# A change to a kernel

A Trainium2 kernel in raw Bass. Each change is traced through the code before it is run; then its result is given, and at the end why.

## The inputs

The reference program's inputs, by name, type and shape:

~~~text
x: float32 [32, 32, 128]
ctx_1024: float32 [32, 257, 128]
mask_BxSxS2_ik0: int32 [32, 32, 257]
mask_Bx1x1xS2_ik0: int32 [32, 1, 1, 257]
L0_xattn_Wq: float32 [128, 128]
L0_xattn_bq: float32 [128]
L0_xattn_Wk: float32 [128, 128]
L0_xattn_bk: float32 [128]
L0_xattn_Wv: float32 [128, 128]
L0_xattn_bv: float32 [128]
L0_xattn_Wo: float32 [128, 128]
L0_xattn_bo: float32 [128]
L0_attn_w_qkv: float32 [128, 384]
L0_attn_b_qkv: float32 [384]
L0_attn_w_proj: float32 [128, 128]
L0_attn_b_proj: float32 [128]
L0_ffn_ln_g: float32 [128]
L0_ffn_ln_b: float32 [128]
L0_ffn_abel_w: float32 [128, 128]
L0_ffn_abel_b: float32 [128]
L0_ffn_gate_w_moe: float32 [128, 8]
L0_ffn_gate_b_moe: float32 [8]
L0_ffn_w1: float32 [8, 128, 512]
L0_ffn_b1: float32 [8, 512]
L0_ffn_w2: float32 [8, 512, 128]
L0_ffn_b2: float32 [8, 128]
L0_ffn_gens: float32 [3, 128, 128]
L0_ffn_mix_w: float32 [256, 1]
L0_ffn_mix_b: float32 [1]
L1_xattn_Wq: float32 [128, 128]
L1_xattn_bq: float32 [128]
L1_xattn_Wk: float32 [128, 128]
L1_xattn_bk: float32 [128]
L1_xattn_Wv: float32 [128, 128]
L1_xattn_bv: float32 [128]
L1_xattn_Wo: float32 [128, 128]
L1_xattn_bo: float32 [128]
L1_attn_qK: float32 [128, 128]
L1_attn_qV: float32 [128, 128]
L1_attn_kK: float32 [128, 128]
L1_attn_kV: float32 [128, 128]
L1_attn_vK: float32 [128, 128]
L1_attn_vV: float32 [128, 128]
L1_attn_pK: float32 [128, 128]
L1_attn_pV: float32 [128, 128]
L1_attn_fK: float32 [512, 128]
L1_attn_fV: float32 [512, 128]
L1_ffn_router_w: float32 [8, 128]
L1_ffn_router_b: float32 [8]
L1_ffn_W: float32 [8, 128, 256]
L1_ffn_V: float32 [8, 128, 256]
L1_ffn_W_out: float32 [8, 256, 128]
~~~

## The kernel

This version passes the check below. Parts that the changes do not touch are left out, as marked.

~~~python
import concourse.bass as bass
from concourse import mybir
from contextlib import ExitStack
NB, NQ, NK, D = 32, 32, 257, 128
TOKENS = NB * NQ
P = 128
TILES = TOKENS // P
BPT = P // NQ
GROUPS = 2
TPG = TILES // GROUPS
GW = TPG * P
H, HD = 16, D // 16
HG = 4
HPG = H // HG
KC = NK // P
LAST = KC * P
NE, DF, DH = 8, 4 * D, 256
# ... lines 18 to 21 left out
def perceiver(nc, io, out_d):
    fp32, fp32r, i32, u32 = mybir.dt.float32, mybir.dt.float32r, mybir.dt.int32, mybir.dt.uint32
    ALU, ACT, AX = mybir.AluOpType, mybir.ActivationFunctionType, mybir.AxisListType.X
    ctx = ExitStack()
    with ctx:
        def sb(name, shape, dt=fp32):
            return ctx.enter_context(nc.sbuf_tensor(name, shape, dt))
# ... lines 29 to 33 left out
        in_stages.update({
            "scores": {"b": TILES, "c": GROUPS, "f3": TILES, "f": GROUPS, "fp": GROUPS, "ff": TILES},
            "max": {"b": TILES, "f3": GROUPS, "fp": GROUPS, "ff": TILES},
            "exp": {"b": TILES, "c": GROUPS, "f3": GROUPS, "f": GROUPS, "fp": GROUPS, "ff": TILES},
            "pT": {"b": TILES, "c": TILES, "f3": 3 * GROUPS, "f": TILES, "fp": GROUPS, "ff": TILES},
# ... lines 39 to 45 stand in the diff
            "x_bias": {st: GROUPS for st in "bce"}, "obT": {st: GROUPS for st in "ce"}, "projected": {st: GROUPS for st in "ce"},
            "x": {st: GROUPS for st in "cdef"}, "x_res": {st: GROUPS for st in "df"},
            "wT_p": {"m": 1, "b": 1, "d": 1, "f": 2, "g": 1}, "wT": {"m": 1, "b": 1, "d": 1, "f": 2, "g": 1},
# ... lines 49 to 57 left out
        def sem(name):
            name = stage_of(name)[1]
            if name not in sems:
                sems[name] = ctx.enter_context(nc.semaphore(name))
            return sems[name]
        def nth(name, n):
            stage, rest = stage_of(name)
            if stage is not None:
                stages = list(in_stages[rest])
                n = n + sum(in_stages[rest][st] for st in stages[:stages.index(stage)])
            return sem(name), n
# ... lines 69 to 71 left out
        hT = sb("hT", [P, TOKENS])
        qT = sb("qT", [P, TOKENS])
        kT = sb("kT", [P, TOKENS])
        oT = sb("oT", [P, TOKENS])
        aT = sb("aT", [P, TOKENS])
        r1 = sb("r1", [P, NB * KC * D])
        ctxT = sb("ctxT", [P, NB, NK])
        r3 = sb("r3", [P, 4096])
        r4 = sb("r4", [P, 4096])
        parts = sb("parts", [P, 4096])
        r6 = sb("r6", [P, 4096])
        ctx_last = sb("ctx_last", [NB, D])
        ident = sb("ident", [P, P])
        ones = sb("ones", [P, P])
        blk = sb("blk", [P, HG, HPG])
        head_mask = sb("head_mask", [P, HPG])
# ... lines 88 to 93 stand in the diff
        var_eps = sb("var_eps", [P, 2, TILES])
        rstd = sb("rstd", [P, 2, TILES])
        minus_half = sb("minus_half", [P, 2 * TILES])
# ... lines 97 to 101 left out
        w_qkv = sb("w_qkv", [P, 3 * D])
# ... lines 103 to 110 left out
        head_max = sb("head_max", [P, GROUPS, HG, TPG * HPG])
        head_sum = sb("head_sum", [P, GROUPS, HG, TPG * HPG])
        head_inv = sb("head_inv", [P, GROUPS, HG, TPG * HPG])
# ... lines 114 to 138 left out
        top8 = sb("top8", [P, TILES, 8])
        top_index = sb("top_index", [P, TILES, 8], u32)
        top_f = sb("top_f", [P, TILES, 2])
# ... lines 142 to 148 stand in the diff
        e_group = sb("e_group", [4 * HG, HG])
        e_last_in = sb("e_last_in", [P, 2, BPT * HG])
        e_v_last = sb("e_v_last", [BPT * HG, 2, D])
# ... lines 152 to 166 left out
        def group_bank(g, k):
            return bank[4 * g + k]
        def gx(t, g):
            return t[:, g * TPG:(g + 1) * TPG, :] if len(t.shape) == 3 else t[:, g * GW:(g + 1) * GW]
# ... lines 171 to 194 left out
        def link(eng, key, ins):
            eng.wait_ge(sem("step_" + key), mark(key, ins))
        def k_heads(g):
            return (r4 if g == 0 else r1)[:, 0:TPG * 512].rearrange("p (j b n) -> p j b n", j=TPG, b=BPT)
        def v_heads(g):
# ... lines 200 to 205 stand in the diff
            return r6[:, g * 2048:(g + 1) * 2048].rearrange("p (j a n) -> p j a n", j=TPG, a=HG)
        def b_probs(t):
            return r3[:, t * NK:(t + 1) * NK]
        def b_probsT(t):
            return r6[:, 1536 + t * LAST:1536 + (t + 1) * LAST]
        b_last = r6[:, 0:TILES * NB].rearrange("p (t b) -> p t b", t=TILES)
        b_lastT = r6[0:NB, 512:512 + TILES * P].rearrange("p (t n) -> p t n", t=TILES)
# ... lines 213 to 217 left out
        e_mask = [r6[:, i * BPT * NK:(i + 1) * BPT * NK].bitcast(i32).rearrange("p (b k) -> p b k", b=BPT) for i in range(2)]
        e_ctx = ring(r6, 2 * BPT * NK, LAST)
        e_probs = [(r3[:, b * HG * NK:(b + 1) * HG * NK] if b < 3 else r4[:, 0:HG * NK]).rearrange("p (g k) -> p g k", g=HG)
                   for b in range(BPT)]
        e_v = ring(kT, 0, LAST).rearrange("p b (c d) -> p b c d", c=KC)
        e_probsT = [r4[:, HG * NK + i * KC * 512:HG * NK + (i + 1) * KC * 512].rearrange("p (c g n) -> p c g n", c=KC, g=HG) for i in range(2)]
        e_inv_tok = aT[:, 0:2 * P].rearrange("p (s n) -> p s n", s=2)
        e_scaled = h[:, 0:2, :].rearrange("p s (h q) -> p s h q", h=HPG)
        F0 = 5 * BPT * NK
        w_v = r1[:, F0:F0 + 4 * D].rearrange("p (i d) -> p i d", i=4)
# ... lines 228 to 231 left out
        before = r1[:, G0:G0 + P]
# ... lines 233 to 235 left out
        def patterns(g):
            return r3[:, g * 2048:g * 2048 + 1536].rearrange("p (j i n) -> p j i n", j=TPG, i=3)
        def p_probs(g):
            return r3[:, g * 2048:g * 2048 + 512].rearrange("p (j n) -> p j n", j=TPG)
# ... lines 240 to 244 left out
        moe = kT[:, :].rearrange("p (t d) -> p t d", t=TILES)
        moeT = aT
        mixed = h
        def hidden(slot):
            return (r3 if slot == 0 else r4)[:, :].rearrange("p (c n) -> p c n", c=4)
        def nonabel_p(g, half):
            return bank[6 * g + half][:, 0:2 * (D + 1)].rearrange("p (j n) -> p j n", j=2)
        def x_part(part):
            return parts[:, part * TOKENS:(part + 1) * TOKENS]
        def w1_part(slot, part):
            at = 2 * TOKENS + (2 * slot + part) * DF
            return parts[:, at:at + DF]
# ... lines 257 to 266 left out
        def _(sp):
# ... lines 268 to 274 left out
            sp.dma_start(bo_row[:, :], io["L0_xattn_bo"].rearrange("(a n) -> a n", a=1).broadcast_to([P, D])).then_inc(sem("b_w_loaded"), 16)
# ... lines 276 to 281 left out
            sp.dma_start(w_qkv[:, :], io["L0_attn_w_qkv"]).then_inc(sem("c_w_loaded"), 16)
# ... lines 283 to 285 left out
            sp.dma_start(bproj_row[:, :], io["L0_attn_b_proj"].rearrange("(a n) -> a n", a=1).broadcast_to([P, D])).then_inc(sem("c_w_loaded"), 16)
# ... lines 287 to 297 left out
            ):
                sp.dma_start(dst, src).then_inc(sem("d_w_loaded"), 16)
# ... lines 300 to 303 left out
            sp.dma_start(bo1_row[:, :], io["L1_xattn_bo"].rearrange("(a n) -> a n", a=1).broadcast_to([P, D])).then_inc(sem("e_w_loaded"), 16)
            for i, name in enumerate(("qK", "kK", "vK")):
                sp.dma_start(w_b[:, i, :], io["L1_attn_" + name]).then_inc(sem("f_w_loaded"), 16)
            sp.dma_start(router_row[:, :], io["L1_ffn_router_b"].rearrange("(a n) -> a n", a=1).broadcast_to([P, NE])).then_inc(sem("g_w_loaded"), 16)
            sp.wait_ge(sem("b_av"), TILES)
            sp.dma_start(router_rows[:, :], io["L1_ffn_router_w"]).then_inc(sem("g_w_loaded"), 16)
            for i, name in enumerate(("qV", "kV", "vV", "pV")):
                sp.dma_start(w_v[:, i, :], io["L1_attn_" + name]).then_inc(sem("f_w_loaded"), 16)
# ... lines 312 to 325 left out
            def load_mask(t, slot):
                src = io["mask_Bx1x1xS2_ik0"].rearrange("b a c k -> (a c) (b k)")[:, bass.ds(t * BPT * NK, BPT * NK)]
                sp.dma_start(r6[:, slot * BPT * NK:(slot + 1) * BPT * NK].bitcast(i32),
                             src.broadcast_to([P, BPT * NK])).then_inc(sem(f"e_mask_loaded{slot}"), 16)
# ... lines 330 to 360 left out
            mh = minus_half[:, 0:n * TPG].rearrange("p (n t) -> p n t", n=n)
            nc.gpsimd.tensor_tensor(rstd[:, 0:n, sl], var_eps[:, 0:n, sl], mh, ALU.pow).then_inc(sem(ph + "_rstd"), 1)
        def pool_add_row(gp, ph, g, row, loaded):
# ... lines 364 to 378 stand in the diff
                tile = src[:, g * GW + j * P:g * GW + (j + 1) * P].rearrange("p (b k) -> p b k", b=BPT)
                i = nc.scalar.activation(v_in(g)[:, j, :, :].rearrange("p b (h k) -> p b h k", h=HPG),
# ... lines 381 to 386 stand in the diff
                i = nc.gpsimd.tensor_copy(dst, head_inv[:, g, :, j * HPG:(j + 1) * HPG].unsqueeze(3).broadcast_to([P, HG, HPG, HD]))
            i.then_inc(sem(ph + "_inv_tok"), 1)
        def pool_split_w1(gp, ph, e, slot):
            loads, ups = (16, 8) if ph == "d" else (32, 4)
            w, high, low = w1[:, slot, :], w1_part(slot, 0), w1_part(slot, 1)
            if not (isinstance(e, int) and e < 2):
                gp.wait_ge(*nth(ph + "_up", ups * (e - 1)))
            wait_alone(gp, ph + f"_w1_loaded{slot}", loads // 2 * (e - slot) + loads)
            nc.gpsimd.tensor_copy(high.bitcast(fp32r), w).then_inc(sem(ph + "_w1_high"), 1)
            gp.wait_ge(*nth(ph + "_w1_high", e + 1))
            nc.gpsimd.tensor_tensor(low.bitcast(fp32r), w, high, ALU.subtract).then_inc(sem(ph + "_w1_split"), 1)
        def pool_split_other_w1(gp, ph):
            with gp.Fori(1, NE // 2) as pair_of_experts:
                for slot in range(2):
                    pool_split_w1(gp, ph, 2 * pair_of_experts + slot, slot)
        @block.gpsimd
        def _(gp):
            nc.gpsimd.memset(minus_half[:, :], -0.5)
            nc.gpsimd.memset(ident[:, :], 0.0)
# ... lines 406 to 411 left out
            link(gp, "g", nc.gpsimd.memset(last_mask[:, :, :], 1.0))
            def keep(t, pattern, base, chan, fill, op=ALU.is_ge):
                link(gp, "g", nc.gpsimd.affine_select(out=t, in_=t, compare_op=op, fill=fill, base=base,
                                                      pattern=pattern, channel_multiplier=chan))
            keep(ident[:, :], [[-1, P]], 0, 1, 1.0, ALU.not_equal)
            keep(blk[:, :, :], [[-NQ, HG], [-HD, HPG]], 0, 1, 0.0)
            keep(blk[:, :, :], [[NQ, HG], [HD, HPG]], HD - 1, -1, 0.0)
            keep(v_mask[:, :, :, :], [[0, HG], [-NQ, HPG], [0, HD]], 0, 1, 0.0)
            keep(v_mask[:, :, :, :], [[0, HG], [NQ, HPG], [0, HD]], NQ - 1, -1, 0.0)
# ... lines 421 to 425 left out
            link(gp, "g", nc.gpsimd.iota(iota_i[:, :], pattern=[[1, NE]], base=0, channel_multiplier=0))
# ... lines 427 to 432 left out
            link(gp, "g", nc.gpsimd.memset(before[:, :], 1.0))
            nc.gpsimd.affine_select(out=before[:, :], in_=before[:, :], compare_op=ALU.is_ge, fill=0.0, base=-1,
                                    pattern=[[1, P]], channel_multiplier=-1).then_inc(sem("g_before"), 1)
            for g in range(GROUPS):
# ... lines 437 to 444 stand in the diff
                pool_rstd(gp, "d", g, 2)
            for g in range(GROUPS):
                gp.wait_ge(*nth("d_normed", g + 1))
                nc.gpsimd.tensor_tensor(gx(x, g), gx(x, g), gx(res, g), ALU.add).then_inc(sem("d_x_res"), 1)
            for g in range(GROUPS):
                gp.wait_ge(*nth("d_x_res", g + 1))
                gp.wait_ge(sem("d_abel"), g + 1)
                nc.gpsimd.tensor_tensor(gx(x, g), gx(x, g), gx(abel, g), ALU.add).then_inc(sem("d_x_abel"), 1)
            pool_split_other_w1(gp, "d")
            def prepare_keys(t, slot, b):
# ... lines 455 to 459 left out
                if b == 0:
                    nc.gpsimd.tensor_copy(e_last_in[:, slot, :].rearrange("p (b g) -> p b g", b=BPT),
                                          ctxT[:, bass.ds(BPT * t, BPT), LAST:NK].broadcast_to([P, BPT, HG]))
                nc.gpsimd.tensor_copy(e_ctx[:, b, :], ctxT[:, bass.ds(BPT * t + b, 1), 0:LAST].rearrange("p a k -> p (a k)")).then_inc(sem("e_prep"), 1)
            def prepare_queries(t, slot, b):
                nc.gpsimd.tensor_tensor(e_q[:, b, :].rearrange("p (h q) -> p h q", h=HPG),
                                        qT[:, bass.ds(t * P + b * NQ, NQ)].unsqueeze(1).broadcast_to([P, HPG, NQ]),
                                        head_mask[:, :].unsqueeze(2).broadcast_to([P, HPG, NQ]), ALU.mult).then_inc(sem("e_q"), 1)
            def pool_step(t, slot, b):
                gp.wait_ge(sem("e_exp"), BPT * t + (b + 1))
                nc.gpsimd.tensor_tensor(e_p_last[:, b, b * HG:(b + 1) * HG], e_probs[b][:, :, LAST:NK].rearrange("p g a -> p (g a)"),
                                        ones[:, 0:HG], ALU.mult).then_inc(sem("e_p_last"), 1)
                gp.wait_ge(sem("e_inv"), BPT * t + (b + 1))
                nc.gpsimd.tensor_tensor(e_inv_tok[:, b % 2, :].rearrange("p (g f) -> p g f", g=HG),
                                        e_inv[:, b * HG:(b + 1) * HG].unsqueeze(2).broadcast_to([P, HG, NQ]),
                                        v_mask[:, :, :, :].rearrange("p g h d -> p g (h d)"), ALU.mult).then_inc(sem("e_inv_tok"), 1)
# ... lines 476 to 483 left out
                prepare_queries(0, 0, b)
            for g in range(GROUPS):
                pool_add_row(gp, "e", g, bo1_row, ("e_w_loaded", 16 * 8))
# ... lines 487 to 492 stand in the diff
                pool_inv_tok(gp, "f", g)
            for g in range(GROUPS):
                pool_rstd(gp, "f2", g, 1)
            for g in range(GROUPS):
                gp.wait_ge(sem("f_x2"), g + 1)
                nc.gpsimd.tensor_tensor(gx(x, g), gx(x, g), gx(res, g), ALU.add).then_inc(sem("f_x_res"), 1)
# ... lines 499 to 501 left out
        def dve_layer_norm(v, ph, g, src, twice=False):
            t0 = g * TPG
            for j in range(t0, t0 + TPG):
                i = nc.vector.bn_stats(stats[:, j, :], src[:, j, :])
            link(v, "v", i)
            for j in range(t0, t0 + TPG):
                i = nc.vector.bn_aggr(mean_var[:, j, :], stats[:, j, :])
            link(v, "v", i)
            var = mean_var[:, t0:t0 + TPG, 1:2].rearrange("p t a -> p (t a)")
            i = nc.vector.tensor_scalar(var_eps[:, 0, t0:t0 + TPG], var, EPS, None, ALU.add)
            if twice:
                i = nc.vector.tensor_scalar(var_eps[:, 1, t0:t0 + TPG], var, 1.0 + EPS, EPS * EPS, ALU.mult, ALU.add)
            i.then_inc(sem(ph + "_var"), 1)
        def dve_normalise(v, ph, g, src, n=0, dst=h, done="_h"):
            t0 = g * TPG
            v.wait_ge(*nth(ph + "_rstd", g + 1))
            for j in range(t0, t0 + TPG):
                i = nc.vector.tensor_scalar(dst[:, j, :], src[:, j, :], mean_var[:, j, 0:1], rstd[:, n, j:j + 1],
                                            ALU.subtract, ALU.mult)
            i.then_inc(sem(ph + done), 1)
        def pe_transpose_group(pe, g, src, k, ready):
            for s, n in ready:
                pe.wait_ge(*nth(s, n))
# ... lines 525 to 542 stand in the diff
                pe.wait_ge(*nth(ph + "_shifted", HG * (g + 1)))
                for j in range(TPG):
                    for b in range(BPT):
                        i = nc.tensor.matmul(group_bank(g, j)[:, b * P:(b + 1) * P], v_in(g)[:, j, b, :], vw, start=True, stop=True)
                    i.then_inc(sem(ph + "_v"), 1)
            for g in range(GROUPS):
                pe.wait_ge(*nth(ph + "_v_heads", TPG * (g + 1)))
                pe.wait_ge(*nth(ph + "_exp", g + 1))
                for j in range(TPG):
                    for a in range(HG):
                        i = nc.tensor.transpose(group_bank(g, j)[:, a * P:(a + 1) * P], probs(g)[:, a, j, :], ident[:, :])
                    i.then_inc(sem(ph + "_pT"), 1)
            for g in range(GROUPS):
                for j in range(TPG):
                    pe.wait_ge(*nth(ph + "_probsT", g * TPG + TPG))
                    for b in range(BPT):
                        for a in range(HG):
                            at = j * P + b * NQ
                            i = nc.tensor.matmul(group_bank(g, 0)[a * NQ:(a + 1) * NQ, at:at + NQ],
                                                 v_heads(g)[:, j, b, a * NQ:(a + 1) * NQ],
                                                 probsT(g)[:, j, a, b * NQ:(b + 1) * NQ],
                                                 start=True, stop=True, tile_position=(0, a * NQ))
                pe.wait_ge(*nth(ph + "_inv_tok", g + 1))
# ... lines 566 to 582 stand in the diff
            for g in range(GROUPS):
                for j in range(TPG):
                    v.wait_ge(*nth(ph + "_v", g * TPG + j + 1))
                    nc.vector.tensor_tensor(v_heads(g)[:, j, :, :], group_bank(g, j)[:, :].rearrange("p (b n) -> p b n", b=BPT),
# ... lines 587 to 594 stand in the diff
                nc.vector.tensor_tensor(oT[:, g * GW:(g + 1) * GW], group_bank(g, 0)[:, :], aT[:, g * GW:(g + 1) * GW],
                                        ALU.mult).then_inc(sem(ph + "_oT"), 1)
        def act_self_attention(a_, ph, v_src, v_ready):
            for g in range(GROUPS):
                act_v_in(a_, ph, g, v_src, v_ready)
            for g in range(GROUPS):
# ... lines 601 to 604 left out
                i.then_inc(sem(ph + "_exp"), 1)
# ... lines 606 to 610 left out
            for g in range(GROUPS):
                a_.wait_ge(*nth(ph + "_out", g + 1))
                nc.scalar.activation(aT[:, g * GW:(g + 1) * GW], group_bank(g, 1)[:, :], ACT.Copy).then_inc(sem(ph + "_inv_rows"), 1)
# ... lines 614 to 620 left out
        def dve_top2(v, ph):
            for t in range(TILES):
                i = nc.vector.max(out=top8[:, t, :], in_=logits[:, t, :])
            link(v, "v", i)
# ... lines 625 to 629 left out
            link(v, "v", nc.vector.tensor_copy(top_f[:, :, :], top_index[:, :, 0:2]))
            for k in range(2):
                i = nc.vector.tensor_tensor(pick[:, k, :, :], iota8[:, :].unsqueeze(1).broadcast_to([P, TILES, NE]),
                                            top_f[:, :, k:k + 1].broadcast_to([P, TILES, NE]), ALU.is_equal)
            if ph == "g":
                link(v, "v", i)
                nc.vector.tensor_tensor(picked[:, :, :], pick[:, 0, :, :], pick[:, 1, :, :], ALU.add).then_inc(sem("g_picked_before"), 1)
                for t in range(1, TILES):
                    v.wait_ge(sem("g_picked_before"), t)
                    nc.vector.tensor_tensor(picked_before[:, t, :], picked_before[:, t - 1, :], picked[:, t - 1, :], ALU.add).then_inc(sem("g_picked_before"), 1)
            v.wait_ge(*nth(ph + "_top_tanh", 1))
            nc.vector.tensor_scalar(top_p[:, 0, :], top_p[:, 1, :], -0.5, 0.5, ALU.mult, ALU.add)
            link(v, "v", nc.vector.tensor_scalar(top_p[:, 2, :], top_p[:, 1, :], 0.5, 0.5, ALU.mult, ALU.add))
            for k in range(2):
                i = nc.vector.tensor_tensor(pick[:, k, :, :], pick[:, k, :, :], top_p[:, 2 * k, :].unsqueeze(2).broadcast_to([P, TILES, NE]), ALU.mult)
            link(v, "v", i)
        def dve_accumulate(v, ph, e, groups=range(GROUPS)):
# ... lines 647 to 656 left out
        def _(pe):
# ... lines 658 to 699 left out
            nc.tensor.transpose(bank[7][:, 0:NB], ctx_last[:, :], ident[0:NB, 0:NB]).then_inc(sem("ctx_last_p"), 1)
            for n in range(NB // 2):
# ... lines 702 to 705 left out
                for b in range(2):
                    for c in range(KC):
                        i = nc.tensor.transpose(bank[n % 4][:, (b * KC + c) * P:(b * KC + c + 1) * P], ctx_keys[:, 2 * n + b, c, :], ident[:, :])
# ... lines 709 to 712 left out
            for g in range(GROUPS):
                for j in range(TPG):
                    t = g * TPG + j
                    for b in range(BPT):
                        i = nc.tensor.matmul(group_bank(g, j)[b * NQ:(b + 1) * NQ, 0:NK], kT[:, t * P + b * NQ:t * P + (b + 1) * NQ],
                                             ctxT[:, BPT * t + b, :], start=True, stop=True, tile_position=(0, b * NQ))
                    i.then_inc(sem("b_scores"), 1)
            for t in range(TILES):
                pe.wait_ge(*nth("b_exp", t + 1))
                for c in range(KC):
                    nc.tensor.transpose(bank[t][:, c * P:(c + 1) * P], b_probs(t)[:, c * P:(c + 1) * P], ident[:, :])
                pe.wait_ge(sem("b_last"), t + 1)
                nc.tensor.transpose(bank[t][0:NB, KC * P:KC * P + P], b_last[:, t, :], ident[:, :]).then_inc(sem("b_pT"), 1)
            for t in range(TILES):
                pe.wait_ge(*nth("b_probsT", t + 1))
                nc.tensor.matmul(bank[t][:, 0:D], b_lastT[:, t, :], ctx_last[:, :], start=True, stop=False)
                for c in range(KC):
                    for b in range(BPT):
                        i = nc.tensor.matmul(bank[t][b * NQ:(b + 1) * NQ, 0:D], b_probsT(t)[:, c * P + b * NQ:c * P + (b + 1) * NQ],
                                             ctx_keys[:, BPT * t + b, c, :], start=False, stop=c == KC - 1,
                                             tile_position=(0, b * NQ))
# ... lines 734 to 739 left out
            for g in range(GROUPS):
                pe.wait_ge(sem("b_voT"), g + 1)
                for j in range(TPG):
                    t = g * TPG + j
                    i = nc.tensor.matmul(group_bank(g, 3)[:, j * P:(j + 1) * P], aT[:, t * P:(t + 1) * P], w_aT[:, 2, :], start=True, stop=True)
# ... lines 745 to 748 left out
            for g in range(GROUPS):
                pe.wait_ge(*nth("c_hT", g + 1))
                nc.tensor.matmul(group_bank(g, 1)[:, :], w_qkv[:, D:2 * D], gx(hT, g), start=True, stop=True).then_inc(sem("c_k_p"), 1)
# ... lines 752 to 758 stand in the diff
                    t = g * TPG + j
                    i = nc.tensor.matmul(group_bank(g, 2)[:, j * P:(j + 1) * P], oT[:, t * P:(t + 1) * P], w_proj[:, :], start=True, stop=True)
                i.then_inc(sem("c_projected"), 1)
# ... lines 762 to 764 left out
            nc.tensor.transpose(group_bank(1, 1)[:, 0:4 * NE], b1_rows[:, :], ident[0:4 * NE, 0:4 * NE]).then_inc(sem("d_wT_p"), 1)
# ... lines 766 to 872 left out
            def scores(t, slot, b):
# ... lines 874 to 877 left out
                for g in range(HG):
                    rows = slice(g * NQ, (g + 1) * NQ)
                    nc.tensor.matmul(bank[g][:, 0:NK], e_q[rows, b, :], e_k[rows, b, :], start=True, stop=True,
                                     tile_position=(g * NQ, 0)).then_inc(sem("e_scores"), 1)
            def transpose_probs(t, slot, b):
# ... lines 883 to 885 left out
                nc.tensor.transpose(bank[7][0:BPT * HG, 2 * P:3 * P], e_p_last[:, b, :], ident[:, :]).then_inc(sem("e_p_last_p"), 1)
# ... lines 887 to 893 left out
            def outputs(t, slot, b):
# ... lines 895 to 904 left out
                nc.tensor.transpose(bank[7][:, P:2 * P], e_inv_tok[:, b % 2, :], ident[:, :]).then_inc(sem("e_out"), 1)
# ... lines 906 to 934 left out
            for i_ in range(3):
                i = nc.tensor.transpose(bank[2][:, i_ * P:(i_ + 1) * P], w_b[:, i_, :], ident[:, :])
            i.then_inc(sem("f_wT_p"), 1)
            for i_ in range(4):
                i = nc.tensor.transpose(bank[3][:, i_ * P:(i_ + 1) * P], f_k[:, i_, :], ident[:, :])
# ... lines 940 to 949 left out
            for g in range(GROUPS):
                pe.wait_ge(sem("f_patterns"), g + 1)
                for k in range(3):
                    for j in range(TPG):
                        i = nc.tensor.transpose(group_bank(g, k)[:, j * P:(j + 1) * P], patterns(g)[:, j, k, :], ident[:, :])
                    i.then_inc(sem("f3_pT"), 1)
            for g in range(GROUPS):
                pe.wait_ge(sem("f_aqT"), g + 1)
                nc.tensor.matmul(group_bank(g, 3)[:, :], w_v[:, 0, :], gx(hT, g), start=True, stop=True).then_inc(sem("f_q_p"), 1)
                pe.wait_ge(sem("f_akT"), g + 1)
                nc.tensor.matmul(group_bank(g, 0)[:, :], w_v[:, 1, :], gx(aT, g), start=True, stop=True).then_inc(sem("f_k_p"), 1)
# ... lines 961 to 967 stand in the diff
                    t = g * TPG + j
                    i = nc.tensor.matmul(group_bank(g, 2)[:, j * P:(j + 1) * P], oT[:, t * P:(t + 1) * P], w_aT[:, 3, :], start=True, stop=True)
                i.then_inc(sem("fp_scores"), 1)
            for g in range(GROUPS):
                pe.wait_ge(*nth("fp_exp", g + 1))
                for j in range(TPG):
                    i = nc.tensor.transpose(group_bank(g, 3)[:, j * P:(j + 1) * P], p_probs(g)[:, j, :], ident[:, :])
                i.then_inc(sem("fp_pT"), 1)
            for g in range(GROUPS):
                pe.wait_ge(sem("f_ppT"), g + 1)
                for j in range(TPG):
                    t = g * TPG + j
                    i = nc.tensor.matmul(group_bank(g, 0)[:, j * P:(j + 1) * P], aT[:, t * P:(t + 1) * P], w_v[:, 3, :], start=True, stop=True)
# ... lines 981 to 988 left out
            for g in range(GROUPS):
                for j in range(TPG):
                    pe.wait_ge(*nth("ff_exp", g * TPG + j + 1))
                    for c in range(4):
                        i = nc.tensor.transpose(group_bank(g, j)[:, c * P:(c + 1) * P], f_probs(g)[:, j, c, :], ident[:, :])
# ... lines 994 to 1001 left out
            nc.tensor.transpose(bank[2][:, 0:NE], router_rows[:, :], ident[0:NE, 0:NE]).then_inc(sem("g_wT_p"), 1)
# ... lines 1003 to 1049 left out
        def _(a_):
            def out_of_bank(dst, src, wait, done, bias=None, scale=None):
# ... lines 1052 to 1210 left out
        def _(v):
            eye3 = ident[:, :].unsqueeze(1).broadcast_to([P, 3, D])
            bank3 = bank[4][:, 0:3 * P].rearrange("p (i n) -> p i n", i=3)
            def dve_expm_step(n):
                if n == 0:
                    v.wait_ge(sem("gen_loaded"), 16)
                    nc.vector.scalar_tensor_tensor(taylor[:, :, :], gen[:, :, :], 1.0 / (ORDER << SQUARINGS), eye3, ALU.mult, ALU.add).then_inc(sem("taylor"), 1)
                elif n < ORDER:
                    v.wait_ge(sem("taylor_p"), n)
                    nc.vector.scalar_tensor_tensor(taylor[:, :, :], bank3, 1.0 / ((ORDER - n) << SQUARINGS), eye3, ALU.mult, ALU.add).then_inc(sem("taylor"), 1)
# ... lines 1221 to 1228 left out
            link(v, "v", nc.vector.tensor_reduce(head_mask[:, :], blk[:, :, :].rearrange("p g h -> p h g"), AX, ALU.add))
            link(v, "v", nc.vector.tensor_reduce(causal[:, :], causal4[:, :, :].rearrange("p b k -> p k b"), AX, ALU.add))
            i = nc.vector.tensor_copy(iota8[:, :], iota_i[:, :])
            link(v, "v", nc.vector.tensor_reduce(e_group[:, :], e_group16[:, :, :].rearrange("p b g -> p g b"), AX, ALU.add))
# ... lines 1233 to 1248 left out
            link(v, "v", nc.vector.tensor_scalar(b_mask, b_mask.bitcast(i32), 0, NEG, ALU.is_equal, ALU.mult))
            masked_at, max_at = {}, {}
            for t in range(TILES + 2):
                if t < TILES:
                    v.wait_ge(*nth("b_scores", t + 1))
                    masked_at[t] = mark("v", nc.vector.scalar_tensor_tensor(b_probs(t), bank[t][:, 0:NK], q_bk[:, t:t + 1], b_mask[:, t, :], ALU.add, ALU.add))
                if 1 <= t <= TILES:
                    v.wait_ge(sem("step_v"), masked_at[t - 1])
                    max_at[t - 1] = mark("v", nc.vector.tensor_reduce(row_max[:, t - 1:t], b_probs(t - 1), AX, ALU.max))
                if t >= 2:
                    v.wait_ge(sem("step_v"), max_at[t - 2])
                    nc.vector.tensor_scalar(row_max[:, TILES + t - 2:TILES + t - 1], row_max[:, t - 2:t - 1], -D ** -0.5, None, ALU.mult).then_inc(sem("b_max"), 1)
            for t in range(TILES):
                v.wait_ge(*nth("b_exp", t + 1))
                nc.vector.tensor_scalar(b_last[:, t, :], last_mask[:, t, :], b_probs(t)[:, LAST:NK], None, ALU.mult).then_inc(sem("b_last"), 1)
# ... lines 1264 to 1267 left out
            for g in range(GROUPS):
                v.wait_ge(*nth("b_x_bias", g + 1))
                v.wait_ge(*nth("b_out", g + 1))
                link(v, "v", nc.vector.tensor_tensor(gx(x, g), gx(x, g), group_bank(g, 3)[:, :].rearrange("p (j n) -> p j n", j=TPG), ALU.add))
            for g in range(GROUPS):
# ... lines 1273 to 1279 stand in the diff
                nc.vector.tensor_tensor(gx(x, g), gx(x, g), group_bank(g, 2)[:, :].rearrange("p (j n) -> p j n", j=TPG), ALU.add).then_inc(sem("c_x"), 1)
            v.wait_ge(*nth("c_x", GROUPS))
            for g in range(GROUPS):
# ... lines 1283 to 1290 left out
            link(v, "v", nc.vector.tensor_tensor(logits[:, :, :], bank[7][:, 0:TILES * NE].rearrange("p (t e) -> p t e", t=TILES),
                                                 gate_row[:, :].unsqueeze(1).broadcast_to([P, TILES, NE]), ALU.add))
            dve_top2(v, "d")
            by_expert = w_token[:, :, :].rearrange("p e t -> p t e")
            nc.vector.tensor_tensor(by_expert, pick[:, 0, :, :], pick[:, 1, :, :], ALU.add).then_inc(sem("d_w_token"), 1)
            for g in range(GROUPS):
                v.wait_ge(sem("d_abel_p"), g + 1)
                nc.vector.tensor_tensor(gx(abel, g), bank[6 + g][:, :].rearrange("p (j n) -> p j n", j=TPG),
                                        abel_row[:, :].unsqueeze(1).broadcast_to([P, TPG, D]), ALU.add).then_inc(sem("d_abel_s"), 1)
            nc.vector.tensor_scalar(mix_half[:, :], mix_b[:, :], 0.5, None, ALU.mult)
            for g in range(GROUPS):
                v.wait_ge(*nth("d_down", g + 1))
                for j in range(TPG):
                    t = g * TPG + j
                    i = nc.vector.tensor_scalar(moe[:, t, :], bank[4 + g][:, j * P:(j + 1) * P], w_token[:, 0, t:t + 1], None, ALU.mult)
                i.then_inc(sem("d_acc"), 1)
            for g in range(GROUPS):
                v.wait_ge(sem("d_moe_b2"), g + 1)
                v.wait_ge(*nth("d_acc", g + 1))
                nc.vector.tensor_tensor(gx(moe, g), bank[6 + g][:, :].rearrange("p (j n) -> p j n", j=TPG), gx(moe, g), ALU.add).then_inc(sem("d_acc"), 1)
            v.wait_ge(sem("d_abel"), GROUPS)
            for t in range(TILES):
                i = nc.vector.tensor_tensor_reduce(out=mixed[:, t, :], in0=abel[:, t, :], in1=mix_row[:, :], scale=1.0, scalar=0.0,
                                                   op0=ALU.mult, op1=ALU.add, accum_out=mix_z[:, 0, t:t + 1])
            link(v, "v", i)
# ... lines 1316 to 1352 left out
            def keys_out(t, slot, b):
                v.wait_ge(sem("e_prep"), BPT * t + (b + 1))
                v.wait_ge(sem("e_k_p"), BPT * t + (b + 1))
                nc.vector.scalar_tensor_tensor(e_k[:, b, :], bank[4][:, 0:NK], cols[:, BK1:BK1 + 1], e_keep[:, b, :], ALU.add, ALU.mult).then_inc(sem("e_k"), 1)
                nc.vector.tensor_scalar(e_add[:, b, :], e_keep[:, b, :], 1.0, 10000.0 * HD ** 0.5, ALU.subtract, ALU.mult).then_inc(sem("e_add"), 1)
            def last_values_out(t, slot, b):
                if b == 0:
                    v.wait_ge(sem("e_v_last_p"), t + 1)
                    nc.vector.tensor_tensor(e_v_last[:, slot, :].rearrange("p (g f) -> p g f", g=HG),
                                            bank[7][0:BPT * HG, 3 * P:4 * P].rearrange("p (g f) -> p g f", g=HG),
                                            e_group[:, :].unsqueeze(2).broadcast_to([BPT * HG, HG, NQ]), ALU.mult).then_inc(sem("e_v_last"), 1)
            def masked(t, slot, b):
                for g in range(HG):
# ... lines 1366 to 1369 left out
                    i = nc.vector.tensor_tensor_reduce(out=e_probs[b][:, g, :], in0=bank[g][:, 0:NK], in1=e_add[:, b, :], scale=1.0,
                                                       scalar=-3e38, op0=ALU.add, op1=ALU.max, accum_out=e_max[:, n:n + 1])
                i.then_inc(sem("e_max"), 1)
                v.wait_ge(sem("e_max"), BPT * t + (b + 1))
                nc.vector.tensor_scalar(e_nmax[:, b * HG:(b + 1) * HG], e_max[:, b * HG:(b + 1) * HG], -HD ** -0.5, None, ALU.mult).then_inc(sem("e_masked"), 1)
            def dve_step(t, slot, b):
# ... lines 1376 to 1384 left out
                nc.vector.tensor_copy(e_scaled[:, 0, :, :], bank[7][:, P:2 * P].rearrange("p (h q) -> p h q", h=HPG)).then_inc(sem("e_scale"), 1)
                v.wait_ge(sem("e_scale"), BPT * t + (b + 1))
                nc.vector.tensor_tensor(e_scaled[:, 1, :, :], bank[7][:, 0:P].rearrange("p (h q) -> p h q", h=HPG), e_scaled[:, 0, :, :],
                                        ALU.mult).then_inc(sem("e_scaled"), 1)
                v.wait_ge(sem("e_scaled"), BPT * t + (b + 1))
                nc.vector.tensor_reduce(oT[:, bass.ds(t * P + b * NQ, NQ)], e_scaled[:, 1, :, :].rearrange("p h q -> p q h"),
                                        AX, ALU.add).then_inc(sem("e_done"), 1)
# ... lines 1392 to 1396 left out
            for g in range(GROUPS):
                v.wait_ge(*nth("e_x_bias", g + 1))
                v.wait_ge(*nth("e_projected", g + 1))
                nc.vector.tensor_tensor(gx(x, g), gx(x, g), group_bank(g, 0)[:, :].rearrange("p (j n) -> p j n", j=TPG), ALU.add).then_inc(sem("e_x"), 1)
            v.wait_ge(*nth("e_x", GROUPS))
            for g in range(GROUPS):
                dve_layer_norm(v, "f", g, x, twice=True)
            for g in range(GROUPS):
# ... lines 1405 to 1410 stand in the diff
                    i = nc.vector.tensor_reduce(f_max[:, k0:k1, t:t + 1], scores_of(t), AX, ALU.max)
                link(v, "v", i)
                a, b = tiles[0], tiles[-1] + 1
                nc.vector.tensor_scalar(f_nmax[:, k0:k1, a:b], f_max[:, k0:k1, a:b], -D ** -0.5, None, ALU.mult).then_inc(sem(done), 1)
# ... lines 1415 to 1418 left out
            for g in range(GROUPS):
                v.wait_ge(*nth("f3_exp", g + 1))
                sl = slice(g * TPG, (g + 1) * TPG)
                link(v, "v", nc.vector.reciprocal(f_inv[:, 0:3, sl], f_sum[:, 0:3, sl]))
                for k in range(3):
# ... lines 1424 to 1430 stand in the diff
                link(v, "v", nc.vector.tensor_reduce(f_max[:, 3, sl], group_bank(g, 2)[:, :].rearrange("p (j n) -> p j n", j=TPG), AX, ALU.max))
                nc.vector.tensor_scalar(f_nmax[:, 3, sl], f_max[:, 3, sl], -D ** -0.5, None, ALU.mult).then_inc(sem("fp_max"), 1)
            for g in range(GROUPS):
                v.wait_ge(*nth("fp_exp", g + 1))
                sl = slice(g * TPG, (g + 1) * TPG)
                link(v, "v", nc.vector.reciprocal(f_inv[:, 3, sl], f_sum[:, 3, sl]))
                v.wait_ge(*nth("fp_out", g + 1))
                for j in range(TPG):
                    t = g * TPG + j
                    i = nc.vector.scalar_tensor_tensor(res[:, t, :], group_bank(g, 0)[:, j * P:(j + 1) * P], f_inv[:, 3, t:t + 1], res[:, t, :], ALU.mult, ALU.add)
# ... lines 1441 to 1445 left out
            for t in range(TILES):
                v.wait_ge(*nth("ff_scores", t + 1))
                link(v, "v", nc.vector.tensor_reduce(f_max[:, 4, t:t + 1], group_bank(t // TPG, t % TPG)[:, :], AX, ALU.max))
                nc.vector.tensor_scalar(f_nmax[:, 4, t:t + 1], f_max[:, 4, t:t + 1], -D ** -0.5, None, ALU.mult).then_inc(sem("ff_max"), 1)
# ... lines 1450 to 1452 left out
            for g in range(GROUPS):
                v.wait_ge(*nth("ff_exp", TPG * (g + 1)))
                sl = slice(g * TPG, (g + 1) * TPG)
                link(v, "v", nc.vector.reciprocal(f_inv[:, 4, sl], f_sum[:, 4, sl]))
                v.wait_ge(*nth("f_x_res", g + 1))
                v.wait_ge(*nth("ff_out", g + 1))
                for j in range(TPG):
                    t = g * TPG + j
                    i = nc.vector.scalar_tensor_tensor(x[:, t, :], group_bank(g, 0)[:, j * P:(j + 1) * P], f_inv[:, 4, t:t + 1], x[:, t, :], ALU.mult, ALU.add)
# ... lines 1462 to 1469 left out
            link(v, "v", nc.vector.tensor_tensor(logits[:, :, :], bank[7][:, 0:TILES * NE].rearrange("p (t e) -> p t e", t=TILES),
                                                 router_row[:, :].unsqueeze(1).broadcast_to([P, TILES, NE]), ALU.add))
            dve_top2(v, "g")
            def gated_hidden(e, slot):
                for n in range(4):
                    c, g = n // GROUPS, n % GROUPS
                    v.wait_ge(sem("g_silu"), 4 * e + (n + 1))
                    nc.vector.tensor_tensor(hidden(slot)[:, c, g * GW:(g + 1) * GW], bank[2 * (n % 2)][:, :], silu_b(n), ALU.mult).then_inc(sem("g_hidden"), 1)
# ... lines 1478 to 1480 left out
            link(v, "v", nc.vector.tensor_tensor(pick[:, 0, :, :], pick[:, 0, :, :], pick[:, 1, :, :], ALU.add))
            link(v, "v", nc.vector.tensor_tensor(by_expert, pick[:, 0, :, :], kept[:, :, :], ALU.mult))
# ... lines 1483 to 1491 left out
            for g in range(GROUPS):
                v.wait_ge(*nth("g_acc", 2 * NE + (g + 1)))
                nc.vector.tensor_tensor(gx(x, g), gx(x, g), gx(moe, g), ALU.add).then_inc(sem("x_final"), 1)
_OUT = ((32, 32, 128), "float32")
def kernel(**inputs):
# ... lines 1497 to 1502 left out
    for name, value in inputs.items():
        a = _np.ascontiguousarray(value)
        arrays[f"in_{name}"] = a
        io[name] = nc.dram_tensor(f"in_{name}", a.shape, _mybir.dt.from_np(a.dtype), kind="ExternalInput").ap()
# ... lines 1507 to 1510 left out
~~~

## The check

Each version is built for the chip and then run in the instruction-level simulator with its race detector on. The run must end, and the outputs must be finite and agree with the reference within bounds. A version can fail by a data race, a semaphore race, a deadlock, NaN or inf, wrong values, a read of memory that it has not written, or a refusal by the build. The simulator fills memory that was never written with NaN and refuses most reads of bytes that still belong to an earlier tile.

## Change 1, to the kernel above

~~~diff
--- before.py
+++ after.py
@@ -39,7 +39,7 @@
             "out": {"c": GROUPS, "f": GROUPS, "fp": GROUPS, "ff": GROUPS},
         })
         in_stages.update({name: {"c": n, "f": n} for name, n in
-                          (("v_in", GROUPS), ("v", TILES), ("v_heads", TILES), ("k_heads", GROUPS), ("shifted", GROUPS * HG), ("inv_tok", GROUPS),
+                          (("v_in", GROUPS), ("v", TILES), ("v_heads", TILES), ("k_heads", 1), ("k_heads_late", GROUPS), ("sums", GROUPS), ("shifted", GROUPS * HG), ("inv_tok", GROUPS),
                            ("inv_rows", GROUPS), ("oT", GROUPS), ("k_p", GROUPS), ("kT", GROUPS))})
         in_stages.update({
             "q_p": {st: GROUPS for st in "bcef"}, "qT": {st: GROUPS for st in "bcef"},
@@ -88,6 +88,7 @@
         v_mask = sb("v_mask", [P, HG, HPG, HD])
         causal4 = sb("causal4", [P, BPT, NQ])
         causal = sb("causal", [P, NQ])
+        ident_r = sb("ident_r", [P, P])
         last_mask = sb("last_mask", [P, TILES, NB])
         stats = sb("stats", [P, TILES, 6])
         mean_var = sb("mean_var", [P, TILES, 2])
@@ -142,7 +143,8 @@
         top_p = sb("top_p", [P, 3, TILES])
         pick = sb("pick", [P, 2, TILES, NE])
         w_token = sb("w_token", [P, NE, TILES])
-        w_tokenT = sb("w_tokenT", [NE, TOKENS])
+        w_tokenT = r6[0:NE, 3 * TOKENS:4 * TOKENS]
+        causal_r = parts[:, 0:512]
         w_e = sb("w_e", [P, 4, D])
         bo1_row = sb("bo1_row", [P, D])
         e_group16 = sb("e_group16", [4 * HG, BPT, HG])
@@ -200,6 +202,10 @@
             return (r4 if g == 0 else r1)[:, TPG * 512:2 * TPG * 512].rearrange("p (j b n) -> p j b n", j=TPG, b=BPT)
         def probs(g):
             return r3[:, g * 2048:(g + 1) * 2048].rearrange("p (a j n) -> p a j n", a=HG, j=TPG)
+        def probs_rows(g):
+            return r3[:, g * 2048:(g + 1) * 2048].rearrange("p (m k) -> p m k", k=NQ)
+        def quarter_sums(g):
+            return aT[:, g * GW:(g + 1) * GW].rearrange("p (m k) -> p m k", k=NQ // 4)
         def v_in(g):
             return r6[:, g * 2048:(g + 1) * 2048].rearrange("p (j b n) -> p j b n", j=TPG, b=BPT)
         def probsT(g):
@@ -364,15 +370,31 @@
             gp.wait_ge(*nth(loaded[0], loaded[1]))
             gp.wait_ge(*nth(ph + "_h", g + 1))
             nc.gpsimd.tensor_tensor(gx(x, g), gx(x, g), row[:, :].unsqueeze(1).broadcast_to([P, TPG, D]), ALU.add).then_inc(sem(ph + "_x_bias"), 1)
-        def dve_k_heads(v, ph, g):
-            v.wait_ge(*nth(ph + "_kT", g + 1))
-            for j in range(TPG):
-                src = kT[:, g * GW + j * P:g * GW + (j + 1) * P].rearrange("p (b k) -> p b k", b=BPT)
-                i = nc.vector.tensor_tensor(
-                    k_heads(g)[:, j, :, :].rearrange("p b (h k) -> p b h k", h=HPG),
-                    src.unsqueeze(2).broadcast_to([P, BPT, HPG, NQ]),
-                    head_mask[:, :].unsqueeze(1).unsqueeze(3).broadcast_to([P, BPT, HPG, NQ]), ALU.mult)
+        def keys_by_head(engine, g, j):
+            src = kT[:, g * GW + j * P:g * GW + (j + 1) * P].rearrange("p (b k) -> p b k", b=BPT)
+            return engine.tensor_tensor(
+                k_heads(g)[:, j, :, :].rearrange("p b (h k) -> p b h k", h=HPG),
+                src.unsqueeze(2).broadcast_to([P, BPT, HPG, NQ]),
+                head_mask[:, :].unsqueeze(1).unsqueeze(3).broadcast_to([P, BPT, HPG, NQ]), ALU.mult)
+        def dve_k_heads(v, ph):
+            v.wait_ge(*nth(ph + "_kT", 1))
+            for j in range(2):
+                i = keys_by_head(nc.vector, 0, j)
             i.then_inc(sem(ph + "_k_heads"), 1)
+        def pool_k_heads(gp, ph):
+            for g in range(GROUPS):
+                gp.wait_ge(*nth(ph + "_kT", g + 1))
+                for j in range(2 * (1 - g), TPG):
+                    i = keys_by_head(nc.gpsimd, g, j)
+                i.then_inc(sem(ph + "_k_heads_late"), 1)
+        def pool_sums(gp, ph, g):
+            gp.wait_ge(*nth(ph + "_exp", g + 1))
+            if g:
+                gp.wait_ge(*nth(ph + "_sums", g))
+            each = probs_rows(g)
+            half = h[:, :, :].rearrange("p t d -> p (t d)").rearrange("p (m k) -> p m k", k=NQ // 2)
+            link(gp, "g", nc.gpsimd.tensor_tensor(half, each[:, :, 0:NQ // 2], each[:, :, NQ // 2:NQ], ALU.add))
+            nc.gpsimd.tensor_tensor(quarter_sums(g), half[:, :, 0:NQ // 4], half[:, :, NQ // 4:NQ // 2], ALU.add).then_inc(sem(ph + "_sums"), 1)
         def act_v_in(a_, ph, g, src, ready):
             a_.wait_ge(*nth(ready, g + 1))
             for j in range(TPG):
@@ -381,6 +403,7 @@
                                          tile.unsqueeze(2).broadcast_to([P, BPT, HPG, NQ]), ACT.Copy)
             i.then_inc(sem(ph + "_v_in"), 1)
         def pool_inv_tok(gp, ph, g):
+            gp.wait_ge(*nth(ph + "_sums", GROUPS))
             gp.wait_ge(*nth(ph + "_inv", g + 1))
             for j in range(TPG):
                 dst = h[:, g * TPG + j, :].rearrange("p (a h d) -> p a h d", a=HG, h=HPG)
@@ -437,8 +460,10 @@
                 pool_rstd(gp, "c", g, 1)
             for g in range(GROUPS):
                 pool_add_row(gp, "c", g, bproj_row, ("c_w_loaded", 16 * 6))
-            for e in range(2):
-                pool_split_w1(gp, "d", e, e)
+            pool_k_heads(gp, "c")
+            for g in range(GROUPS):
+                pool_split_w1(gp, "d", g, g)
+                pool_sums(gp, "c", g)
             for g in range(GROUPS):
                 pool_inv_tok(gp, "c", g)
             for g in range(GROUPS):
@@ -487,6 +512,9 @@
             over_batches(gp, pool_step)
             for g in range(GROUPS):
                 pool_rstd(gp, "f", g, 2)
+            pool_k_heads(gp, "f")
+            for g in range(GROUPS):
+                pool_sums(gp, "f", g)
             for e in range(2):
                 pool_split_w1(gp, "g", e, e)
             for g in range(GROUPS):
@@ -525,18 +553,25 @@
             for j in range(TPG):
                 i = nc.tensor.transpose(group_bank(g, k)[:, j * P:(j + 1) * P], src[:, g * TPG + j, :], ident[:, :])
             return i
-        def pe_self_attention(pe, ph, vw):
+        def pe_self_attention(pe, ph, vw, causal_mask):
             for g in range(GROUPS):
                 pe.wait_ge(*nth(ph + "_qT", g + 1))
-                pe.wait_ge(*nth(ph + "_k_heads", g + 1))
-                for j in range(TPG):
+                if causal_mask:
+                    pe.wait_ge(sem("f_causal"), 1)
+                    pe.wait_ge(*nth(ph + "_kT", g + 1))
+                    for a in range(HG):
+                        nc.tensor.matmul(group_bank(g, a)[:, :], ident_r[:, :].bitcast(fp32r), causal_r.bitcast(fp32r), start=True, stop=False)
+                pe.wait_ge(*nth(ph + "_k_heads", 1))
+                for j in range(TPG):
+                    if j == 2 * (1 - g):
+                        pe.wait_ge(*nth(ph + "_k_heads_late", g + 1))
                     for a in range(HG):
                         for b in range(BPT):
                             at = g * GW + j * P + b * NQ
                             i = nc.tensor.matmul(group_bank(g, a)[b * NQ:(b + 1) * NQ, j * P:(j + 1) * P],
                                                  qT[a * NQ:(a + 1) * NQ, at:at + NQ],
                                                  k_heads(g)[a * NQ:(a + 1) * NQ, j, b, :],
-                                                 start=True, stop=True, tile_position=(a * NQ, b * NQ))
+                                                 start=not causal_mask, stop=not causal_mask or j == TPG - 1, tile_position=(a * NQ, b * NQ))
                 i.then_inc(sem(ph + "_scores"), 1)
             for g in range(GROUPS):
                 pe.wait_ge(*nth(ph + "_v_in", g + 1))
@@ -566,17 +601,13 @@
                 for j in range(TPG):
                     i = nc.tensor.transpose(group_bank(g, 1)[:, j * P:(j + 1) * P], h[:, g * TPG + j, :], ident[:, :])
                 i.then_inc(sem(ph + "_out"), 1)
-        def dve_self_attention(v, ph, causal_mask):
-            for g in range(GROUPS):
-                dve_k_heads(v, ph, g)
+        def dve_self_attention(v, ph):
+            dve_k_heads(v, ph)
             for g in range(GROUPS):
                 v.wait_ge(*nth(ph + "_scores", g + 1))
                 for a in range(HG):
                     s = group_bank(g, a)[:, :].rearrange("p (m k) -> p m k", k=NQ)
                     d = probs(g)[:, a, :, :].rearrange("p j n -> p (j n)").rearrange("p (m k) -> p m k", k=NQ)
-                    if causal_mask:
-                        link(v, "v", nc.vector.tensor_tensor(d, s, causal[:, :].unsqueeze(1).broadcast_to([P, TPG * HPG, NQ]), ALU.add))
-                        s = d
                     link(v, "v", nc.vector.tensor_reduce(head_max[:, g, a, :], s, AX, ALU.max))
                     nc.vector.tensor_tensor(d, s, head_max[:, g, a, :].unsqueeze(2).broadcast_to([P, TPG * HPG, NQ]),
                                             ALU.subtract).then_inc(sem(ph + "_shifted"), 1)
@@ -587,8 +618,8 @@
                                             v_mask[:, :, :, :].rearrange("p g h d -> p (g h d)").unsqueeze(1).broadcast_to([P, BPT, P]),
                                             ALU.mult).then_inc(sem(ph + "_v_heads"), 1)
             for g in range(GROUPS):
-                v.wait_ge(*nth(ph + "_exp", g + 1))
-                link(v, "v", nc.vector.tensor_reduce(head_sum[:, g, :, :], r3[:, g * 2048:(g + 1) * 2048].rearrange("p (m k) -> p m k", k=NQ), AX, ALU.add))
+                v.wait_ge(*nth(ph + "_sums", g + 1))
+                link(v, "v", nc.vector.tensor_reduce(head_sum[:, g, :, :], quarter_sums(g), AX, ALU.add))
                 nc.vector.reciprocal(head_inv[:, g, :, :], head_sum[:, g, :, :]).then_inc(sem(ph + "_inv"), 1)
             for g in range(GROUPS):
                 v.wait_ge(*nth(ph + "_inv_rows", g + 1))
@@ -752,7 +783,7 @@
                 nc.tensor.matmul(group_bank(g, 2)[:, :], w_qkv[:, 0:D], gx(hT, g), start=True, stop=True).then_inc(sem("c_q_p"), 1)
             for g in range(GROUPS):
                 pe.wait_ge(*nth("c_qT", g + 1))
-            pe_self_attention(pe, "c", w_qkv[:, 2 * D:3 * D])
+            pe_self_attention(pe, "c", w_qkv[:, 2 * D:3 * D], False)
             for g in range(GROUPS):
                 pe.wait_ge(*nth("c_obT", g + 1))
                 for j in range(TPG):
@@ -961,7 +992,7 @@
             for g in range(GROUPS):
                 pe.wait_ge(*nth("f_qT", g + 1))
                 pe.wait_ge(*nth("f_kT", g + 1))
-            pe_self_attention(pe, "f", w_v[:, 2, :])
+            pe_self_attention(pe, "f", w_v[:, 2, :], True)
             for g in range(GROUPS):
                 pe.wait_ge(*nth("f_oT", g + 1))
                 for j in range(TPG):
@@ -1273,7 +1304,7 @@
                 dve_layer_norm(v, "c", g, x)
             for g in range(GROUPS):
                 dve_normalise(v, "c", g, x)
-            dve_self_attention(v, "c", False)
+            dve_self_attention(v, "c")
             for g in range(GROUPS):
                 v.wait_ge(*nth("c_x_bias", g + 1))
                 v.wait_ge(*nth("c_projected", g + 1))
@@ -1405,6 +1436,9 @@
                 dve_normalise(v, "f", g, x, n=1)
             for g in range(GROUPS):
                 dve_normalise(v, "f", g, x, dst=res, done="_normed")
+            nc.vector.tensor_copy(ident_r[:, :].bitcast(fp32r), ident[:, :])
+            nc.vector.tensor_copy(causal_r.bitcast(fp32r).rearrange("p (m k) -> p m k", k=NQ),
+                                  causal[:, :].unsqueeze(1).broadcast_to([P, TPG * HPG, NQ])).then_inc(sem("f_causal"), 1)
             def negative_max(ph, kinds, tiles, scores_of, done):
                 k0, k1 = kinds
                 for t in tiles:
@@ -1424,7 +1458,7 @@
                     i = nc.vector.tensor_tensor(patterns(g)[:, :, k, :], patterns(g)[:, :, k, :],
                                                 f_inv[:, k, sl].unsqueeze(2).broadcast_to([P, TPG, D]), ALU.mult)
                 i.then_inc(sem("f_patterns"), 1)
-            dve_self_attention(v, "f", True)
+            dve_self_attention(v, "f")
             for g in range(GROUPS):
                 v.wait_ge(*nth("fp_scores", g + 1))
                 sl = slice(g * TPG, (g + 1) * TPG)
~~~

### Trace

1. Inventory, in diff order.
 - `in_stages`: `k_heads` becomes 1 per stage; `k_heads_late` and `sums` get GROUPS = 2 each.
 - New tensor `ident_r` [128,128], 512 B per partition.
 - `w_tokenT` moves into `r6[0:8, 3072:4096]`; `causal_r` is `parts[:, 0:512]`.
 - New views `probs_rows` (r3) and `quarter_sums` (aT).
 - `keys_by_head` is split: DVE does g=0, j=0,1; Pool does g=0, j=2,3 and all of g=1. `pool_sums` writes `h` and aT.
 - `pool_inv_tok` gains a wait on `sums`; Pool's order changes in c and f.
 - PE scores: in f a causal matmul opens each bank, and the scores accumulate.
 - DVE: the mask add is removed, `head_sum` reads `quarter_sums`, and two copies with `f_causal` are added.

2. Space and shapes. The old `w_tokenT` reserved 1024*4 = 4096 B per partition and `ident_r` adds 512 B, so the total falls. `probs_rows(g)` is 2048/32 = 64 rows of 32. `half` is 8*128 = 1024 = 64*16 elements. `quarter_sums(g)` is 512 = 64*8 = GW. `causal_r` is TPG*HPG*NQ = 16*32 = 512. All agree.

3. Semaphore counts for keys. DVE increments `k_heads` once per stage, after j=1. Pool increments `k_heads_late` after g=0 (j 2,3) and after g=1 (`range(0, 4)`). PE tests `j == 2 * (1 - g)`: at g=0 it waits late>=1 before j=2, and at g=1 late>=2 before j=0. In f the offsets are +1 and +2, the c totals. Each key tile is thus covered before its read.

4. Does Pool write k_heads regions (r4[1024:2048], r1[0:2048]) before earlier readers finish? In c it waits `c_kT`. That follows `c_k_p` on PE, issued after the b matmuls that read ctx_keys, and `c_h`, produced by DVE after its b work. In f, `f_kT` follows `f_k_p`, `f_akT`, `f3_pT` and `f_patterns`, hence all the e-phase DVE reads. DVE's remaining pattern work for g=1 is in r3. The old DVE writer waited on the same `_kT`, but it also came after both pattern loops; no printed line places f data in r4[0:2048] or r1[0:2048] at that time.

5. Removed waits on PE. The old `k_heads` wait for g came from DVE after its earlier bank reads. In f the causal matmul into `group_bank(g, a)` now waits only `f_qT`, `f_causal` and `f_kT`. Could DVE still be reading those banks? The f3 maxima come before the patterns in DVE order, and `f_kT` depends on `f_patterns`. The v transposes in bank (g,2) are evacuated on unprinted lines; DVE goes straight from patterns to self-attention, so the old `k_heads` wait gave no cover there beyond what `f_kT` gives. In c, `dve_k_heads` comes after `c_h`, which follows the bank (g,3) reads. No order is lost on the printed lines.

6. Causal arithmetic. `ident_r.T @ causal_r` puts `causal[p, n % 32]` at row p, column n, which is what the removed DVE add supplied. The start=True matmul covers 128 rows x 512 columns. The Trainium skill's PSUM page says a first matmul clears the bank's bits in the written quadrants and sets those of its columns, and later unflagged matmuls add. Score (a, j, b) writes quadrant b of bank a with start=False, so it adds exactly once. The group is the only one open in that bank, so no second clear occurs.

7. Is `stop` a fault? Only j=3 has stop=True in f, for b=0..3, which closes each quadrant of bank a after its last write. The same page says the last flag has no hardware effect, and the read follows `f_scores`. Row tile a writes only bank a, so different row tiles do not share a bank; the full-array causal matmul precedes them on the one PE queue, and matmuls complete in program order.

8. fp32r legality. Both operands are written through `.bitcast(fp32r)` outputs, as the passing `high.bitcast(fp32r)` does. `f_causal` sits on the second copy; VectorE is a strict FIFO, so the first copy is done by then too. 512 output columns fit one bank. Rounding could touch only 0 and the large mask constant, and products with identity zeros stay 0 for finite values.

9. `causal_r` against other users of `parts`. `x_part(0)` is parts[0:1024], used by d (finished) and g (after f's x). Pool's g-phase `w1_part` starts at 2048, so the overlap is empty during f.

10. `pool_sums` overwrites all of `h` from g=0. Does anything still read group 1 of `h`? PE transposes both groups of `h` before any score matmul, and `_exp` for g=0 follows scores(0). For g=1 there is the wait `_sums` >= g, and the second add follows a `link`. `pool_inv_tok` then waits `sums` = GROUPS before rewriting `h`. GpSimd cores each touch the same partitions throughout.

11. `quarter_sums` in aT: in f, `gx(aT, g)` is read by `f_k_p`, before the scores on PE. ACT rewrites aT as inv_rows only after `_out`, which needs `_inv_tok`, which needs `_inv`, which follows DVE's reduction of aT. In c, the b use of aT precedes `b_out`, hence `c_h`. Where `v_src` lies in f is not printed, but ACT's v_in copies precede its exps.

12. Deadlock in the new Pool order? c: bias adds, k_heads (needs kT), split 0, sums 0 (needs exp), split 1, sums 1, inv_tok. exp needs scores, which need k_heads and late. f: rstd, k_heads, sums, splits, inv_tok; nothing before `f_kT` needs a later Pool instruction. The w1 loads were already waited on ahead of inv_tok in the old order. No cycle.

13. `w_tokenT` in r6[3072:4096]. c's v_in and probsT used that range, but PE read them before `c_out`, and w_token follows `c_x`. e_mask ends at 2056. `e_ctx` starts at 2056; four slots of 256 end at 3080, an 8-column overlap on partitions 0 to 7. When does Pool write slot 3? After `pool_split_other_w1("d")`, whose e=7 waits `d_up` = 48, six experts up. DVE adds `d_moe_b2` right after expert 0, before later accumulation, so the PE read of `w_tokenT` should be well before that. The PE lines are left out; the overlap is the least certain place. Any other d use of r6 is likewise unprinted.

14. Weighing. No printed line yields a fault. The riskiest new access is `w_tokenT` in r6 beside `e_ctx`, closed by the `d_up` wait in `pool_split_w1` together with DVE's wait on `d_moe_b2`; next is the unclosed-per-column accumulation, closed by the j=3 stop on each quadrant. A pass is forecast, with a race as the leading alternative.

Verdict before the run: it passes the check (chance of passing: 77 in 100).

### Result

The version passed the check. It also gave the right result on a Trainium2 chip.

## Why change 1 passed

A near version failed with a data race:

~~~text
RaceCondition: Single-core race (core 0)
WRITE(h) without proper synchronization with prior op READ(h) which is Pool instruction #49, but this WRITE is only synchronized with Pool instructions through #48.
Prior Instruction I-352 :  PL TensorTensor wait:S[step_g]>=15 out=[dt.float32@aT_set+512:[[1024, 128], [1, 512]]] in=[dt.float32@h_set:[[1024, 128], [16, 64], [1, 8]], dt.float32@h_set+8:[[1024, 128], [16, 64], [1, 8]]] op=AluOpType.add  update:S[sums]++1
Current Instruction I-354 :  PL TensorCopy wait:S[inv]>=9 out=[dt.float32@h_set:[[1024, 128], [1, 128]]] in=[dt.float32@head_inv_set:[[128, 128], [16, 4], [1, 4], [0, 8]]] 
~~~

From that version to this one:

~~~diff
--- before.py
+++ after.py
@@ -390,4 +390,6 @@
         def pool_sums(gp, ph, g):
             gp.wait_ge(*nth(ph + "_exp", g + 1))
+            if g:
+                gp.wait_ge(*nth(ph + "_sums", g))
             each = probs_rows(g)
             half = h[:, :, :].rearrange("p t d -> p (t d)").rearrange("p (m k) -> p m k", k=NQ // 2)
@@ -402,4 +404,5 @@
             i.then_inc(sem(ph + "_v_in"), 1)
         def pool_inv_tok(gp, ph, g):
+            gp.wait_ge(*nth(ph + "_sums", GROUPS))
             gp.wait_ge(*nth(ph + "_inv", g + 1))
             for j in range(TPG):
@@ -558,5 +561,5 @@
                     pe.wait_ge(*nth(ph + "_kT", g + 1))
                     for a in range(HG):
-                        nc.tensor.matmul(group_bank(g, a)[:, :], ident_r[:, :].bitcast(fp32r), causal_r[:, :].bitcast(fp32r), start=True, stop=False)
+                        nc.tensor.matmul(group_bank(g, a)[:, :], ident_r[:, :].bitcast(fp32r), causal_r.bitcast(fp32r), start=True, stop=False)
                 pe.wait_ge(*nth(ph + "_k_heads", 1))
                 for j in range(TPG):
@@ -569,5 +572,5 @@
                                                  qT[a * NQ:(a + 1) * NQ, at:at + NQ],
                                                  k_heads(g)[a * NQ:(a + 1) * NQ, j, b, :],
-                                                 start=not causal_mask, stop=True, tile_position=(a * NQ, b * NQ))
+                                                 start=not causal_mask, stop=not causal_mask or j == TPG - 1, tile_position=(a * NQ, b * NQ))
                 i.then_inc(sem(ph + "_scores"), 1)
             for g in range(GROUPS):
~~~

The tightest place is `h`. `half` spans all of `h`, so both `pool_sums` calls and `pool_inv_tok` share it on Pool.

In the near version, `pool_inv_tok` for g=0 waited only for `_inv`. DVE gives that after `v.wait_ge(*nth(ph + "_sums", g + 1))`, so it vouches for group 0's sums alone. The message names the resulting pair: I-352, which writes `aT_set+512` (group 1's `quarter_sums`) while reading `h_set`, and I-354, the copy of `head_inv` into `h`. The copy was ordered through Pool #48, and the read is #49. `gp.wait_ge(*nth(ph + "_sums", GROUPS))` orders it.

The `if g:` wait guards the like pair: group 1's first add overwrites the `half` that group 0's second add reads. In c, `pool_split_w1` with its own Pool wait stands between them; in f they are adjacent, so that line is likely needed there (not run). The near run stopped before showing it.

The deciding rule comes from the message: the checker wants synchronization (a wait or an explicit drain) between two Pool instructions on the same bytes when at least one of them writes. The GPSIMD page of the Trainium skill has each core begin the next instruction after its own share. All these operands start at partition 0, so the near race likely would not harm a chip (not run).

The trace in hindsight. Step 10 decided it: it found both added waits, `_sums` >= g and "`pool_inv_tok` then waits `sums` = GROUPS before rewriting `h`". One remark in step 4 is false but harmless: once `f_kT` arrives DVE has no pattern work left for g=1, since PE waits for `f_patterns` of both groups before its first `f_k_p`.

Steps 5 and 13 rested on left-out lines: the evacuation of bank (g,2), and the PE read of `w_tokenT` before `e_ctx` reuses 8 columns. Step 14 called the latter closed although step 13 had left its PE lines open, and ranked it above `h`. The pass shows no race on either in the simulator, and the chip run gave the right result.

To carry over. When Pool instructions reuse one scratch buffer across groups, check that each rewrite waits for the last group's read, since a semaphore reached through another engine may vouch only for an earlier group.
